# A change to a kernel

A Trainium2 kernel in Tile. Each change is traced through the code before it is run; then its result is given, and at the end why.

## The inputs

From the reference program:

~~~python
kernel_name = 'mk_conv_preact_d4_conv_nhwc16_321fe6'
~~~

The reference program's inputs, by name, type and shape:

~~~text
x: float32 [1024, 16, 16, 16]
L0_conv_core0: float32 [1, 16, 16, 16]
L0_conv_core1: float32 [16, 16, 16, 16]
L0_conv_core2: float32 [16, 16, 16, 1]
L1_conv_conv1_w: float32 [16, 1, 3, 3]
L1_conv_conv1_b: float32 [16]
L1_conv_conv2_w: float32 [16, 1, 3, 3]
L1_conv_conv2_b: float32 [16]
L1_conv_fc0_w: float32 [128, 48]
L1_conv_fc0_b: float32 [128]
L1_conv_fc1_w: float32 [16, 128]
L1_conv_fc1_b: float32 [16]
L2_conv_filters: float32 [3, 3, 16, 16]
L2_conv_bias: float32 [16]
L3_conv_conv1_w: float32 [16, 1, 3, 3]
L3_conv_conv1_b: float32 [16]
L3_conv_conv2_w: float32 [16, 1, 3, 3]
L3_conv_conv2_b: float32 [16]
L3_conv_fc0_w: float32 [128, 48]
L3_conv_fc0_b: float32 [128]
L3_conv_fc1_w: float32 [16, 128]
L3_conv_fc1_b: float32 [16]
~~~

## The kernel

This version passes the check below. Parts that the changes do not touch are left out, as marked.

~~~python
from collections import defaultdict
from contextlib import ExitStack
import concourse.bass as bass
import concourse.tile as tile
from concourse import mybir
from concourse._compat import with_exitstack
from concourse.masks import make_identity
F32 = mybir.dt.float32
BF16 = mybir.dt.bfloat16
AF = mybir.ActivationFunctionType
ALU = mybir.AluOpType
AX = mybir.AxisListType
ENG = mybir.EngineType
ORDERED = {ENG.PE, ENG.DVE, ENG.Activation, ENG.Pool, ENG.SP}
PSUM = bass.MemoryType.PSUM
B, S, C = 1024, 16, 16
P = 128
NB = 512
NCH = B // NB
NL = 32
HID = 128
GN_EPS = 1e-5
ALIVE = 0.1
TERMS = [
# ... lines 25 to 34 left out
XPATS = [(0, 1), (2, None), (None, 0), (1, 2)]
# ... lines 36 to 45 left out
    tiles = defaultdict(lambda: [None, None])
# ... lines 47 to 50 left out
TRIPLES = [
# ... lines 52 to 56 left out
NSLOT = 24
def triple(wo):
    k, w = divmod(3 * wo, S)
    if w >= S - 2:
        n = 2 if w == S - 1 else 3
        return n, 12 + 3 * n
    return w % 2, 6 * k + 3 * (w % 2)
def channel(q, k, g):
    return 12 * q + 3 * ((k - g) % 4) + k
@with_exitstack
def conv_preact_kernel(ctx: ExitStack, tc: tile.TileContext, a: dict, out: bass.AP):
    nc = tc.nc
    V, A, G, T = nc.vector, nc.scalar, nc.gpsimd, nc.tensor
    ctx.enter_context(tc.manual_schedule(engines=ORDERED))
    const = ctx.enter_context(tc.tile_pool(name="const", bufs=1))
    big = ctx.enter_context(tc.tile_pool(name="big", bufs=1))
    dram = ctx.enter_context(tc.tile_pool(name="dram", bufs=1, space=bass.MemoryType.DRAM))
    XN = [big.tile([P, NL, NB], F32, tag=f"xn{i}", name=f"xn{i}") for i in range(2)]
    xf = [
        [dram.tile([8, 4, P, NB], F32, tag=f"xf{l}_{n}", name=f"xf{l}_{n}") for n in range(NCH)]
        for l in range(5)
    ]
    xr = [dram.tile([2, S, P, NB], F32, tag=f"xr{n}", name=f"xr{n}") for n in range(NCH)]
    pool = {}
    def stage(es, sb, ps):
        for key, sizes, kw in (("sb", sb, {}), ("ps", ps, {"space": PSUM})):
            p = es.enter_context(
                tc.tile_pool(name=f"{key}{len(pool)}", bufs=1, reuse_waits="tile", **kw)
            )
            pool[key] = p, sizes
        pool[len(pool)] = None
    def work(shape, tag, name, dt=F32):
        p, sizes = pool["sb"]
        return p.tile(shape, dt, tag=tag, name=name, bufs=sizes[tag])
    def bank(shape, tag, name):
        p, sizes = pool["ps"]
        return p.tile(shape, F32, tag=tag, name=name, bufs=sizes[tag])
    def psum(shape, name):
        return bank(shape, shared[0], name)
    flip, on_vector, shared = [0], [False], ["m"]
    def evac(dst, src):
        flip[0] ^= 1
        if flip[0] and not on_vector[0]:
            A.copy(dst, src)
        else:
            V.tensor_copy(dst, src)
    ident = const.tile([P, P], F32, tag="ident", name="ident")
    make_identity(nc, ident)
    def cst(name, shape, dt=F32):
        return const.tile(shape, dt, tag=name, name=name)
# ... lines 107 to 154 left out
    def nca_weights(pre, room):
        L = {}
        fz = dram.tile([3, S + 2, HID], F32, tag=pre + "fz", name=pre + "fz")
        L["wy"] = wy = dram.tile([3, 4, 2, S, NSLOT, HID], F32, tag=pre + "wy", name=pre + "wy")
        L["pack"] = dram.tile([P, 833], F32, tag=pre + "pk", name=pre + "pk")
        flat = room.rearrange("p n b -> p (n b)")
        def tmp(rows, line, lo, n):
            return flat[0:rows, NB * line + lo : NB * line + lo + n]
        fc0n, fc1n = tmp(HID, 0, 0, 48), tmp(16, 0, 64, HID)
        ones, cb, b0 = tmp(16, 0, 192, 48), tmp(48, 0, 240, 1), tmp(HID, 0, 241, 1)
        fc0t, fcb = tmp(16, 1, 0, 3 * HID), tmp(48, 2, 0, 3 * HID)
        ind = tmp(48, 3, 0, 768).rearrange("p (s r) -> p s r", s=3)
        fs = tmp(9, 5, 0, S * HID)
        tk = tmp(9, 9, 0, 32 * len(TERMS)).rearrange("p (n c) -> p n c", c=32)
        tp = tmp(9, 14, 0, 72 * len(TERMS)).rearrange("p (n f m) -> p n f m", f=2, m=36)
        pk = tmp(P, 10, 0, 833)
        fold_e = [tmp(P, 12, 0, 2 * NB), tmp(P, 3, 0, 2 * NB)]
        zero = tmp(32, 0, 256, HID)
        def inputs():
# ... lines 174 to 180 left out
            for j in range(2):
                nc.sync.dma_start(
                    cb[16 * j + 16 : 16 * j + 32], a[pre + f"conv{j + 1}_b"].unsqueeze(1)
                )
            for m in range(8):
                nc.sync.dma_start(pk[16 * m : 16 * m + 16, 832:833], a[pre + "fc1_b"].unsqueeze(1))
            for s in range(3):
                for base, step in ((s, 1), (15 - s, -1)):
                    G.affine_select(
                        out=ind[:, s], in_=ind[:, s], pattern=[[3 * step, 256]], base=base,
                        channel_multiplier=-16 * step, compare_op=ALU.is_ge, fill=0.0,
                    )
        def dense0():
            pt = psum([16, 3, HID], pre + "pt")
            for s in range(3):
                T.transpose(pt[:, s], fc0n[:, 16 * s : 16 * s + 16], ident)
            evac(fc0t, pt.rearrange("p s k -> p (s k)"))
            nc.sync.dma_start(
                fz[:, 1 : S + 1].rearrange("s h k -> h s k"), fc0t.rearrange("p (s k) -> p s k", s=3)
            )
            nc.sync.dma_start(fz[:, 0], zero[0:3])
            nc.sync.dma_start(fz[:, S + 1], zero[0:3])
        def bias_lines():
            pf = psum([48, 3 * HID], pre + "pf")
            T.matmul(pf, ones, fc0t, start=True, stop=True)
            V.tensor_scalar(fcb, pf, cb, None, ALU.mult)
        def bias_rows():
            pb = psum([HID, 256], pre + "pb")
            for s in range(3):
                T.matmul(
                    pb, fcb[:, HID * s : HID * s + HID], ind[:, s], start=s == 0, stop=s == 2
                )
            V.tensor_scalar(pk[:, 512:768], pb, b0, None, ALU.add)
        def dense1():
            pt = psum([P, 16], pre + "pt1")
            T.transpose(pt, fc1n, ident[0:16, 0:16])
            V.memset(pk[:, 768:832], 0.0)
            for par in range(2):
                evac(pk[:, 768 + 48 * par : 784 + 48 * par], pt)
        def xpats():
            xw = pk[:, 0:512].rearrange("p (n k) -> p n k", n=4)
            V.memset(xw, 0.0)
            for n, pat in enumerate(XPATS):
                for v, s in enumerate(pat):
                    if s is not None:
                        nc.sync.dma_start(xw[16 * v : 16 * v + 16, n], fz[s, 1 : S + 1])
            for g in range(1, 4):
                nc.sync.dma_start(xw[32 * g : 32 * g + 32], xw[0:32])
            nc.sync.dma_start(L["pack"], pk)
        def taps():
            V.memset(tk, 0.0)
            for j in range(2):
                kw_kh_c = a[pre + f"conv{j + 1}_w"].rearrange("c o i j -> (o i) j c")
                for n, terms in enumerate(TERMS):
                    for s, kw in terms:
# ... lines 236 to 246 left out
        def order():
            for f in range(2):
                for k in range(3 - f):
                    for g in range(4):
# ... lines 251 to 253 left out
                        G.tensor_copy(
                            tp[:, :, f, col : col + 4 * len(qs) - 3 : 4],
                            tk[:, :, c0 : c0 + 12 * len(qs) - 11 : 12],
                        )
            for n, pats in enumerate(TRIPLES):
                for i, pat in enumerate(pats):
                    for v in range(2):
                        if pat[v] is None:
                            for s in slots(n, i):
                                nc.sync.dma_start(
# ... lines 264 to 266 left out
        def slots(n, i):
            return [6 * k + 3 * n + i for k in range(3)] if n < 2 else [12 + 3 * n + i]
        def fold(n):
            steps = []
            for f in range(2):
                uses = []
                for m, pats in enumerate(TRIPLES):
                    for i, pat in enumerate(pats):
                        over = m == 2 and i > 0 or m == 3 and i > 1
                        if over == bool(f):
                            for v in range(2):
                                if pat[v] == n:
                                    ks = range(3) if m < 2 else [m - 2]
                                    uses += zip(ks, slots(m, i), [v] * 3)
                if not uses:
                    continue
                e = fold_e[f]
                def half(a2, f=f, e=e):
                    pe = psum([P, NB], pre + "pe")
                    for hh in range(2):
                        h0 = NB * (2 * hh + a2)
                        T.matmul(
                            pe[64 * hh : 64 * hh + 36], tp[:, n, f], fs[:, h0 : h0 + NB],
                            start=True, stop=True,
                        )
                    for hh in range(2):
                        rows = slice(64 * hh, 64 * hh + 36)
                        evac(e[rows, NB * a2 : NB * a2 + NB], pe[rows])
                def send(e=e, uses=uses):
                    for k, s, v in uses:
                        for hh in range(2):
                            r0 = 64 * hh + 12 * k
                            nc.sync.dma_start(
                                wy.rearrange("q g v h s k -> v s (q g) h k")[
                                    v, s, :, 8 * hh : 8 * hh + 8
                                ],
                                e[r0 : r0 + 12].rearrange("p (h k) -> p h k", h=8),
                            )
                steps += [lambda half=half: half(0), 2, lambda half=half: half(1), 2, send]
            return steps
        steps = [inputs, 8, dense0, 4, bias_lines, 4, bias_rows, 3, dense1, 2, xpats, taps, 8, order, 4]
        return L, steps + [x for n in range(len(TERMS)) for x in fold(n) + [8]]
    conv_dram = dram.tile([P, 480], F32, tag="conv_dram", name="conv_dram")
    b2 = cst("b2", [P, 1])
    def conv_weights(room):
        flat = room.rearrange("p n b -> p (n b)")
        fn = flat[:, 0:384].rearrange("p (y w o) -> p y w o", y=3, w=8)
        hn = flat[:, 384:432].rearrange("p (y o) -> p y o", y=3)
        fw = flat[:, 512:896].rearrange("p (y w o v) -> p y w o v", y=3, w=4, v=2)
        hw = flat[:, 896:992].rearrange("p (y o v) -> p y o v", y=3, v=2)
        V.memset(flat[:, 0:432], 0.0)
        V.memset(hw, 0.0)
        f = a["L2_conv_filters"]
        with nc.allow_non_contiguous_dma(reason="weights"):
            for w in range(8):
                for kw in range(3):
                    if 0 <= w + kw - 1 < 8:
                        wi = w + kw - 1
                        nc.sync.dma_start(
                            fn[32 * (wi // 2) + wi % 2 : 32 * (wi // 2) + 32 : 2, :, w],
                            f[:, kw].rearrange("y i o -> i y o"),
                        )
            nc.sync.dma_start(hn[0:32:2], f[:, 2].rearrange("y i o -> i y o"))
            nc.sync.dma_start(hn[97:128:2], f[:, 0].rearrange("y i o -> i y o"))
            for m in range(4):
                for v in range(2):
                    nc.sync.dma_start(
                        b2[32 * m + v : 32 * m + 32 : 2], a["L2_conv_bias"].unsqueeze(1)
                    )
        def spread():
            for y in range(3):
                V.tensor_copy(fw[:, y], fn[:, y].rearrange("p (w v) o -> p w o v", v=2))
            V.tensor_copy(hw[0:32, :, :, 1], hn[0:32])
            V.tensor_copy(hw[96:128, :, :, 0], hn[96:128])
            nc.sync.dma_start(conv_dram, flat[:, 512:992])
        return spread
    g_dram = dram.tile([2, 4, S, 2 * S, 256], F32, tag="g_dram", name="g_dram")
    c_dram = dram.tile([2, 16, 896], F32, tag="c_dram", name="c_dram")
    m_dram = dram.tile([16, P, 2, NB], F32, tag="m_dram", name="m_dram")
    PRODUCTS = [
# ... lines 347 to 354 left out
    def part_tile(p):
        flat = XN[p % 2].rearrange("p n b -> p (n b)")
        x = flat[:, 0:8192].rearrange("p (b t n i) -> p b t n i", b=2, t=4, n=2)
        e = flat[:, 8192:14336].rearrange("p (k t i) -> p k t i", k=3, t=4)
        return x, e
    mr = XN[0].rearrange("p n b -> p (n b)")[:, 14336:16384].rearrange("p (k n i) -> p k n i", k=2, n=2)
    def train_setup(room):
# ... lines 362 to 376 left out
        def cores():
# ... lines 378 to 396 left out
            for a2 in range(2):
                V.memset(ra[a2], 0.0)
                for m, (terms, _, _) in enumerate(PRODUCTS):
                    what = terms.get(a2, {})
                    if len(what) == 2:
                        V.tensor_tensor(ra[a2][:, :, m], c[:, 0], c[:, 1], ALU.add)
                    for b, sign in what.items() if len(what) == 1 else ():
                        V.tensor_scalar(ra[a2][:, :, m], c[:, b], float(sign), None, ALU.mult)
                nc.sync.dma_start(c_dram[a2], ra[a2].rearrange("p s m f -> p (s m f)"))
# ... lines 406 to 411 left out
        def gs(a2, ih):
            g = work([P, 2, 2, NB], "r", "g").rearrange("p a n b -> p (a n b)")
            g = g.rearrange("p (o f) -> p o f", o=S)
            for i2 in range(0, 8, 2):
                pg = bank([P, 2, S, S], "w", "pg")
                for j in range(2):
                    T.matmul(pg[:, j], c1t[:, a2, 8 * ih + i2 + j].rearrange("p w k -> p (w k)"), c2, start=True, stop=True)
                evac(
                    g[:, :, 16 * i2 : 16 * i2 + 32].rearrange("p o (j i) -> p j o i", j=2), pg
                )
            for w in range(4):
                for v in range(2):
# ... lines 424 to 427 left out
                    )
        return [cores] + [lambda a2=a2, ih=ih: gs(a2, ih) for ih in range(2) for a2 in range(2)]
    def line_sum(parts, name, own, dear=False):
        st = {}
        def first():
            if own:
                st["t"] = parts[0]()
                return add(parts[1])()
            st["t"] = work([P, 2, NB], "t4", name)
            V.tensor_tensor(st["t"], parts[0](), parts[1](), ALU.add)
        def add(p):
            return lambda: V.tensor_tensor(st["t"], st["t"], p(), ALU.add)
        def last():
            st["s"] = work([P, NB], "s", name + "s")
            V.tensor_tensor(st["s"], st["t"][:, 0], st["t"][:, 1], ALU.add)
        x = 1.2 if dear else 0.0
        return st, [(1.2 + 2 * x, first)] + [(1.2 + x, add(p)) for p in parts[2:]] + [(0.8, last)]
    def squares(X, l0, n, on_act):
        def piece(l):
            def go():
                q = work([P, 2, NB], "t4", "sq")
                if on_act:
                    A.activation(q, X[:, l : l + 2], AF.Square)
                else:
                    V.tensor_tensor(q, X[:, l : l + 2], X[:, l : l + 2], ALU.mult)
                return q
            return go
        return [piece(l) for l in range(l0, l0 + n, 2)]
    def each(X, l0, n, m, op):
        def piece(l):
            def go():
                part = X[:, l : l + 2]
                V.tensor_tensor(part, part, m().unsqueeze(1).broadcast_to([P, 2, NB]), op)
            return (1.2, go)
        return [piece(l) for l in range(l0, l0 + n, 2)]
    def held(st, q=0):
        def copy():
            st["m", q] = work([P, NB], "s", "m")
            A.copy(st["m", q], st["p"])
        return (0, copy)
    def woven(steps, *more):
        out = []
        for i, step in enumerate(steps):
            out.append(step)
            out += [(0, x) if callable(x) else x for n, x in more if n == i + 1]
        return out
    def rstd(st, rows=slice(0, P)):
        def root():
            st["t"] = work([P, NB], "s", "t")
            A.activation(st["t"][rows], st["ve"][rows], AF.Sqrt)
        def newton():
            ve, t = st["ve"][rows], st["t"][rows]
            st["r"] = work([P, NB], "n", "r")
            r = st["r"][rows]
            V.reciprocal(r, t)
            V.tensor_tensor(t, r, r, ALU.mult)
            V.tensor_tensor(t, t, ve, ALU.mult)
            V.tensor_scalar(t, t, -0.5, 1.5, ALU.mult, ALU.add)
            V.tensor_tensor(r, r, t, ALU.mult)
        return [2, root, 3, (6, newton)]
    def norm_lines(X, on_act=True):
        parts = [lambda l=l: X[:, l : l + 2] for l in range(0, NL, 2)]
        s1, steps = line_sum(parts, "s1", False)
        s2, more = line_sum(squares(X, 0, NL, on_act), "s2", True, not on_act)
        st = {}
        def mean():
            st["p"] = psum([P, NB], "pmean")
            T.matmul(st["p"], gm_wc, s1["s"], start=True, stop=True)
        def var():
            st["v"] = psum([P, NB], "pvar")
            T.matmul(st["v"], gm_wc, s2["s"], start=True, stop=True)
        def keep():
            st["ve"] = work([P, NB], "n", "ve")
            V.tensor_scalar(st["ve"], st["v"], GN_EPS, None, ALU.add)
        steps = steps + [5, mean, 2, held(st), 2] + each(X, 0, NL, lambda: st["m", 0], ALU.subtract)
        steps += more + [5, var, 2, keep] + rstd(st)
        return steps + each(X, 0, NL, lambda: st["r"], ALU.mult)
    def parts_cw(X, on_act):
        st = {}
        N = defaultdict(list)
        for q in range(4):
            l0 = 8 * q
            parts = [lambda l=l: X[:, l : l + 2] for l in range(l0, l0 + 8, 2)]
            s1, more1 = line_sum(parts, "s1", False)
            s2, more2 = line_sum(squares(X, l0, 8, on_act), "s2", True, not on_act)
            N["sums"].append(more1)
            N["sq"].append(each(X, l0, 8, lambda q=q: st["m", q], ALU.subtract) + more2)
            rows = slice(32 * q, 32 * q + 32)
            def mean_q(s1=s1):
                st["p"] = psum([P, NB], "pmean")
                T.matmul(st["p"], gm_cw, s1["s"], start=True, stop=True)
            def var_q(rows=rows, s2=s2):
                st["v"] = psum([P, NB], "pvar")
                T.matmul(
                    st["v"][rows], gv_cw.rearrange("p f j -> p (f j)"), s2["s"],
                    start=True, stop=True,
                )
            def keep_q(rows=rows):
                if "ve" not in st:
                    st["ve"] = work([P, NB], "n", "ve")
                V.tensor_scalar(st["ve"][rows], st["v"][rows], GN_EPS, None, ALU.add)
            def spread_q(rows=rows):
                st["p"] = psum([P, NB], "pr")
                T.matmul(st["p"], sel[rows], st["r"][rows], start=True, stop=True)
            N["mean"].append(mean_q)
            N["var"].append(var_q)
            N["keep"].append(keep_q)
            N["held"].append(held(st, q))
            N["spread"].append(spread_q)
            N["mul"].append(each(X, l0, 8, lambda q=q: st["m", q], ALU.mult))
        return st, N
    def alone(N, q):
        return (
            N["sums"][q] + [3, N["mean"][q], 1, N["held"][q], 1] + N["sq"][q]
            + [3, N["var"][q], 1, N["keep"][q]]
        )
    def norm_cw(X, on_act):
        st, N = parts_cw(X, on_act)
        sums, sq, hold = N["sums"], N["sq"], N["held"]
        mean, var, keep, spread = N["mean"], N["var"], N["keep"], N["spread"]
        steps = sums[0] + woven(sums[1], (2, mean[0]), (3, hold[0])) + [1] + sq[0]
        for q in (1, 2):
            steps += woven(
                sums[q + 1], (2, var[q - 1]), (3, mean[q]), (4, keep[q - 1]), (4, hold[q])
            ) + [2] + sq[q][:4]
            if q == 1:
                steps += sq[q][4:]
        steps += woven(sq[2][4:], (2, mean[3]), (3, hold[3]))
        steps += woven(sq[3], (2, var[2]), (4, keep[2])) + [5, var[3], 2, keep[3]]
        return steps + rstd(st) + [4] + scaled(N, range(4))
    def scaled(N, qs):
        steps = [N["spread"][qs[0]], 2, N["held"][qs[0]], 2]
        for q in qs:
            mul = N["mul"][q]
            if q < qs[-1]:
                mul = woven(mul, (2, N["spread"][q + 1]), (3, N["held"][q + 1]))
            steps += mul
        return steps
    def load_wc(X, src):
        return [
            lambda wh=wh, h=h: nc.sync.dma_start(X[:, 16 * wh + h : 16 * wh + h + 2], rows_wc(src, wh, h, 2))
            for wh in range(2)
            for h in range(0, S, 2)
        ]
    def load_cw(X, src):
        return [
            lambda q=q, w=w: nc.sync.dma_start(
                X[:, 8 * q + w : 8 * q + w + 2], src[w : w + 2, q].rearrange("w p b -> p w b")
            )
            for q in range(4)
            for w in range(0, 8, 2)
        ]
    def tile_cw(t, i):
        return t[i % 8, i // 8]
    def rows_wc(t, wh, h, n=1):
        t = t[4 * wh : 4 * wh + 4].rearrange("w q (c h) b -> (w q c) h b", h=S)
        return t[:, h : h + n]
    def rows_in(t, w):
        return t[w // 2].rearrange("q (c v h) b -> v (q c) h b", v=2, h=S)[w % 2]
    def input_steps(n, tag, lag):
        st = {}
        slots = XN[1].rearrange("p n b -> p (n b)").rearrange("p (s f) -> p s f", s=8)
        X, E = part_tile(0)
        def load(half, bg):
            b0 = n * NB + bg * P
            nc.sync.dma_start(
                slots[:, 4 * half + bg],
                a["x"][b0 : b0 + P, 8 * half : 8 * half + 8].rearrange("b h w c -> b (h w c)"),
            )
        def stats(half, bg):
            if half == 0 and bg == 0:
                st["b"] = work([P, NB], "s", "bn")[:, 0:384].rearrange(
                    "p (g k f e) -> p g k f e", g=4, k=8, f=2
                )
            x = slots[:, 4 * half + bg].rearrange("p (q g i) -> p q g i", g=8, i=2)
            for g in range(8):
                V.bn_stats(st["b"][:, bg, g, half], x[:, :, g])
        def turn(h, wh):
# ... lines 606 to 609 left out
            pt = pt.rearrange("p g b -> p (g b)")
            if wh == 0 and h % 8 < 4:
                A.copy(X[:, h // 8, h % 4, 1], pt)
                if h % 4 == 3:
# ... lines 614 to 624 left out
        def small():
            t = work([P, NB], "n", "small")
            st["mv"] = t[:, 0:64].rearrange("p (g k e) -> p g k e", g=4, k=8)
            st["ve"], st["t"], st["r"] = (
                t[:, 64 + 32 * j : 96 + 32 * j].rearrange("p (g k) -> p g k", g=4) for j in range(3)
            )
            for bg in range(4):
                for g in range(8):
                    V.bn_aggr(st["mv"][:, bg, g], st["b"][:, bg, g])
            V.tensor_scalar(st["ve"], st["mv"][:, :, :, 1], GN_EPS, None, ALU.add)
            A.activation(st["t"], st["ve"], AF.Sqrt)
        def newton():
            ve, t, r = st["ve"], st["t"], st["r"]
            V.reciprocal(r, t)
            V.tensor_tensor(t, r, r, ALU.mult)
            V.tensor_tensor(t, t, ve, ALU.mult)
            V.tensor_scalar(t, t, -0.5, 1.5, ALU.mult, ALU.add)
            V.tensor_tensor(r, r, t, ALU.mult)
        def widen(k):
            st["e", k] = e = work([P, NB], "s", "wide").rearrange("p (g f) -> p g f", g=4)
            src = st["mv"][:, :, :, 0] if k == 0 else st["r"]
            for bg in range(4):
                V.tensor_copy(
                    e[:, bg].rearrange("p (w g i) -> p w g i", w=8, i=2),
                    src[:, bg].unsqueeze(1).unsqueeze(3).broadcast_to([P, 8, 8, 2]),
                )
        def spread(k):
            pt = bank([P, 4, P], tag, "ptmr")
            for bg in range(4):
                T.transpose(pt[:, bg], st["e", k][:, bg], ident)
            A.copy(mr[:, k, n], pt.rearrange("p g b -> p (g b)"))
        loads = [lambda half=half, bg=bg: load(half, bg) for half in range(2) for bg in range(4)]
        halves = []
        for half in range(2):
            steps = []
            for bg in range(4):
                steps.append((2.6, lambda half=half, bg=bg: stats(half, bg)))
            lines = [(h, wh) for wh in range(2) for h in range(8 * half, 8 * half + 8)]
            turns = [(lag, lambda h=h, wh=wh: turn(h, wh)) for h, wh in lines]
            halves.append(steps + turns if tag != "m" else [x for i in range(4) for x in [steps[i]] + turns[4 * i : 4 * i + 4]])
        tail = [(3, small), 1, (1, newton)]
        tail += [(1, lambda: widen(0)), (1, lambda: widen(1)), 1, (0, lambda: spread(0)), (0, lambda: spread(1)), 2]
        return loads, halves, tail
    def normed(p, n, src=None):
        X, E = part_tile(p)
        def op(b, t, k):
            x = X[:, b, t : t + 2, n]
            y = x if k or src is None else X[:, b, t : t + 2, src]
            m = mr[:, k, n].unsqueeze(1).broadcast_to([P, 2, NB])
            V.tensor_tensor(x, y, m, ALU.mult if k else ALU.subtract)
        return [(1.2, lambda b=b, t=t, k=k: op(b, t, k)) for b in range(2) for t in (0, 2) for k in range(2)]
    def combined(p, first):
        X, E = part_tile(p)
        def op(t, k):
            h = slice(t, t + 2)
            x = {(b, n): X[:, b, h, n] for b in range(2) for n in range(2)}
            e = [E[:, j, h] for j in range(3)]
            out, y, z, f = [
                (x[1, 0], x[1, 0], x[0, 0], ALU.subtract),
                (e[0], x[0, 0], x[1, 1], ALU.add),
                (e[2], x[1, 0], e[0], ALU.add),
                (e[1], x[0, 0], x[0, 1], ALU.add),
                (x[0, 1], x[0, 1], x[1, 1], ALU.subtract),
            ][k]
            V.tensor_tensor(out, y, z, f)
        ks = (0,) if first else (4, 1, 3, 2)
        ks = (0,) if first else (1, 3, 2, 4)
        return [(1.2, lambda t=t, k=k: op(t, k)) for k in ks for t in (0, 2)]
    def load_part(p):
        X, E = part_tile(p)
        return [
            lambda n=n, b=b: nc.sync.dma_start(
                X[:, b, :, n],
                xr[n][p // 2, 8 * b + 4 * (p % 2) : 8 * b + 4 * (p % 2) + 4].rearrange("h p b -> p h b"),
            )
            for n in range(2)
            for b in range(2)
        ]
    def part_steps(p):
        steps = load_part(p) + [10] + normed(p, 0) + normed(p, 1)
        return steps + combined(p, True) + combined(p, False)
    def output_steps(n):
        steps = []
        def load(h, st):
            st["x"] = work([P, 2, NB], "xs", "xs")
            st["o"] = work([P, 4, 2, P], "xo", "xo")
            for w in range(S):
                nc.sync.dma_start(
                    st["x"][16 * (w % 8) : 16 * (w % 8) + 16, w // 8], rows_in(xf[4][n], w)[:, h]
                )
        def turn(bg, st):
            pt = psum([P, 2, P], "ptout")
            for wh in range(2):
                T.transpose(pt[:, wh], st["x"][:, wh, bg * P : bg * P + P], ident)
            evac(st["o"][:, bg], pt)
        def store(h, st):
            nc.sync.dma_start(
                out[n * NB : n * NB + NB, h].rearrange("(g b) w c -> b g (w c)", g=4),
                st["o"].rearrange("p g w c -> p g (w c)"),
            )
        sts = [{} for _ in range(S)]
        steps += [lambda: load(0, sts[0]), 4]
        for h in range(S):
            if h + 1 < S:
                steps.append((0, lambda h=h: load(h + 1, sts[h + 1])))
            for bg in range(4):
                steps.append(lambda h=h, bg=bg: turn(bg, sts[h]))
            steps.append((0, lambda h=h: store(h, sts[h])))
        return steps
    st0 = {}
    def layer_train():
        st = st0
        phases = [(0, 0, 2), (0, 2, 7), (1, 0, 7), (2, 0, 7), (3, 0, 7)]
        units = [(ph, q, w) for ph in range(5) for q in range(4) for w in range(4)]
        def gload(u):
            if u >= len(units):
                return
            ph, q, w = units[u]
            st["g", u] = work([P, 2, P], "gq", "gq")
            nc.sync.dma_start(
                st["g", u].rearrange("p v f -> p (v f)"),
                g_dram[phases[ph][0] // 2, w, 4 * q : 4 * q + 4].rearrange("o k f -> (o k) f"),
            )
        def build(u, v):
            if u >= len(units):
                return
            p, m0, m1 = phases[units[u][0]]
            if v == 0:
                st["w", u] = work([P, 28, P], "w", "w")
            w, n = st["w", u], 4 * (m1 - m0)
            pw = [bank([P, n, S], "w", "pw") for _ in range(4)]
            for r in range(4):
                rows = slice(32 * r, 32 * r + 32)
                T.matmul(
                    pw[r], st["g", u][rows, v], st["R"][rows, p % 2, 64 * m0 : 64 * m1],
                    start=True, stop=True,
                )
            for r in range(4):
                A.copy(w[:, 0:n, 32 * r + 16 * v : 32 * r + 16 * v + 16], pw[r])
        def tiles(t, q, w):
            return t[w : w + 5 : 4, q].rearrange("w p b -> p w b")
        def place(u, n):
            ph, q, w = units[u]
            if ph == 4 and n == 0:
                return XN[0][:, 8 * q + w : 8 * q + w + 5 : 4]
            return st["r", u][:, :, n]
        def fetch(u):
            if u >= len(units):
                return
            ph, q, w = units[u]
            st["r", u] = work([P, 2, 2, NB], "r", "r0")
            if ph == 1:
                for (a2, n), j in (((1, 1), 0), ((0, 0), 1)):
                    nc.sync.dma_start(st["r", u][:, a2, n], m_dram[4 * q + w, :, j])
            for n in range(2) if ph > 1 else ():
                nc.sync.dma_start(place(u, n), tiles(xf[1][n], q, w))
        def residual(u):
            ph, q, w = units[u]
            x = st["x"] = work([P, 2, NB], "t4", "res0")
            for c in range(4):
                for v in range(2):
                    r0 = 32 * c + 16 * v
                    l0 = 16 * (2 * w + v) + 4 * q + c
                    nc.sync.dma_start(
                        x[r0 : r0 + 16], xr[ph - 2][:, :, l0].rearrange("a h b -> h a b")
                    )
        def store(u):
            ph, q, w = units[u]
            if ph == 0:
                nc.sync.dma_start(m_dram[4 * q + w], st["r", u][:, 0])
                return
            for n in range(2):
                nc.sync.dma_start(tiles(xf[1][n], q, w), place(u, n))
        def piece(u, k):
            ph, q, w = units[u]
            p, m0, m1 = phases[ph]
            def go():
                X, E = part_tile(p)
                _, what, goes = PRODUCTS[m0 + k]
                po = bank([P, NB], "o", "po0")
                for t in range(4):
                    x = E[:, what, t] if isinstance(what, int) else X[:, what[0], t, what[1]]
                    T.matmul(po, st["w", u][:, 4 * k + t], x, start=t == 0, stop=t == 3)
                if k == 0:
# ... lines 809 to 811 left out
                if k == min(2, m1 - m0 - 1):
                    build(u + 1, 1)
                    gload(u + 2)
                if k == (m1 - m0 - 1 if ph == 3 and q == w == 3 else min(2, m1 - m0 - 1)):
                    fetch(u + 1)
                if k == 1 and ph in (2, 3):
                    residual(u)
                gather(u, k, po, goes)
                if u == len(units) - 1 and k == m1 - m0 - 1:
                    store(u)
            return go
        def gather(u, k, po, goes):
# ... lines 824 to 827 left out
            r = {(a2, n): place(u, n)[:, a2] for a2 in range(2) for n in range(2)}
            if ph == 1 and k == 0:
                V.tensor_tensor(r[1, 0], r[1, 1], r[0, 0], ALU.add)
            for at, sign in goes.items():
                if ph == 1 and at == (0, 1) and k == 0:
                    A.copy(r[at], po)
                elif ph == 1 and at == (1, 1) and k == 1:
                    V.tensor_tensor(r[at], po, r[at], ALU.subtract)
                else:
                    V.tensor_tensor(r[at], r[at], po, ALU.add if sign > 0 else ALU.subtract)
            if k == 4 and ph in (2, 3):
                V.tensor_tensor(place(u, ph - 2), place(u, ph - 2), st["x"], ALU.add)
        def start():
            gload(0)
            gload(1)
            build(0, 0)
            build(0, 1)
            fetch(0)
        steps = []
        for i in range(5):
            p, m0, m1 = phases[i]
            steps.append([piece(u, k) for u in range(16 * i, 16 * i + 16) for k in range(m1 - m0)])
        return start, steps
    conv = {}
    def layer_conv(X, n):
        st = {}
        def start():
            if n == 0:
                conv["w"] = w = work([P, 480], "cv", "convw")
                nc.sync.dma_start(w, conv_dram)
                conv["fw"] = w[:, 0:384].rearrange("p (y m) -> p y m", y=3)
                conv["hw"] = w[:, 384:480].rearrange("p (y m) -> p y m", y=3)
            fetch(0)
        def fetch(h):
            for wh in range(2):
                r = st["r", wh, h] = work([P, NB], "r", "res2")
                nc.sync.dma_start(r.unsqueeze(1), rows_wc(xf[2][n], wh, h))
        def pieces(h):
            ys = [y for y in range(3) if 0 <= h + y - 1 < S]
            def inner(y):
                for wh in range(2):
                    T.matmul(
                        st["po", h][wh], conv["fw"][:, y], X[:, 16 * wh + h + y - 1],
                        start=y == ys[0], stop=y == ys[-1],
                    )
            def first():
                if h + 1 < S:
                    fetch(h + 1)
                if h > 1:
                    store(h - 2)
                st["po", h] = [bank([P, NB], "o", "po2") for _ in range(2)]
                inner(ys[0])
            def across():
                for y in ys[1:-1]:
                    inner(y)
                for y in ys:
                    for wh in range(2):
                        rows, cols = (slice(0, 32), slice(96, 128))[:: 1 - 2 * wh]
                        T.matmul(
                            st["po", h][wh][cols], conv["hw"][rows, y],
                            X[rows, 16 * (1 - wh) + h + y - 1], start=False, stop=False,
                        )
                if h > 0:
                    finish(h - 1)
            def last():
                inner(ys[-1])
                if h == S - 1:
                    finish(h)
                    store(h - 1)
                    store(h)
            return [first, across, last]
        def finish(h):
            for wh in range(2):
                r = st["r", wh, h]
                V.scalar_tensor_tensor(r, st["po", h][wh], b2, r, ALU.add, ALU.add)
        def store(h):
            for wh in range(2):
                nc.sync.dma_start(rows_wc(xf[3][n], wh, h), st["r", wh, h].unsqueeze(1))
        return start, [x for h in range(S) for x in pieces(h)]
    def layer_nca(X, n, l, L, xo=None):
        st = {}
        quads = [(q, w2, v) for q in range(4) for w2 in range(8) for v in range(2)]
        AHEAD, FAR = 2, 3
        BANKS, SKEW = 6, (0, 1, 2, 1)
        def rows_of(q, w2, v):
            return [16 * (4 * q + j) + 2 * w2 + v for j in range(4)]
        def weights(m):
            if m >= len(quads):
                return
            q, w2, v = quads[m]
            slot = triple(2 * w2 + v)[1]
            if q > 0:
                st["wq", m] = work([P, 3, HID], "wq", "wq")
                nc.sync.dma_start(
                    st["wq", m],
                    L["wy"][q - 1].rearrange("g v h s k -> (g v h) s k")[:, slot : slot + 3],
                )
        def lines(m):
            if m >= len(quads) or triple(2 * quads[m][1] + quads[m][2])[0] < 2:
                return
            nx = st["nx", m] = work([P, 2, NB], "nx", "nx")
            for r in rows_of(*quads[m]):
                tiles = row_tiles(r)
                g = tiles[0][0] % 4
                over = [t[0] % C for t in tiles if t[0] % 4 != g]
                c, n1 = over[0], len(over)
                nc.sync.dma_start(
                    nx[32 * g : 32 * g + 32, 0:n1],
                    X[32 * (c % 4) : 32 * (c % 4) + 32, 8 * (c // 4) : 8 * (c // 4) + n1],
                )
        def fetch(i):
            r = st["r", *divmod(i, 8)] = work([P, NB], "r", "res1")
            nc.sync.dma_start(r, tile_cw(xf[l][n], i))
        def start():
            st["m"] = work([P, 8, NB], "mask", "mask", BF16)
            for m in range(AHEAD):
                weights(m)
            for m in range(FAR):
                lines(m)
        def fc1(q, w2, v, hid):
            if v == 0:
                st["po"] = bank([P, NB], "o", "po1")
                if q > 0:
                    fetch(8 * q + w2)
            po = st["po"]
            for j in range(4):
                T.matmul(
                    po[32 * j : 32 * j + 32], nca["w1"][:, v], hid[j], start=v == 0, stop=v == 1
                )
            if v == 1:
                finish(q, w2, po)
        def finish(q, w2, po):
# ... lines 960 to 965 left out
            if q > 0:
                residual(q, w2)
                return
            ws = range(w2 - 1 if w2 else 0, 8 if w2 == 7 else w2)
            def masked():
                for w in ws:
                    mask(w)
                    residual(0, w)
# ... lines 974 to 976 left out
        def flags(w2):
            f = st["f", w2] = work([P, NB], "f", "flags", BF16)
            V.tensor_scalar(f[96:128], X[96:128, w2], ALIVE, None, ALU.is_gt)
        def mask(w2):
            m = st["m"][:, w2]
            cnt = []
            for rg in (slice(96, 128), slice(64, 96)):
                pc = bank([P, NB], "h", "pcnt")
                ds = [d for d in range(3) if 0 <= w2 + d - 1 < 8]
                for d in ds:
# ... lines 987 to 989 left out
                    )
                cnt.append(pc)
            V.tensor_scalar(m, cnt[0], 0.5, None, ALU.is_gt)
            V.scalar_tensor_tensor(m, cnt[1], 0.5, m, ALU.is_gt, ALU.mult)
        def residual(q, w2):
            u, r = st["u", q, w2], st["r", q, w2]
            G.tensor_tensor(u, u, st["m"][:, w2], ALU.mult)
            G.tensor_tensor(r, r, u, ALU.add)
            if xo is None:
                after(7, lambda: nc.sync.dma_start(tile_cw(xf[l + 1][n], 8 * q + w2), r))
            else:
                after(8, lambda: turn(q, w2, r))
        def turn(q, w2, r):
            pt = psum([P, 4, 4, 2, S], "ptx")
            for bg in range(4):
                T.transpose(
                    pt[:, bg].rearrange("p c v h -> p (c v h)"), r[:, bg * P : bg * P + P], ident
                )
            for v in range(2):
                evac(
                    xo[:, :, :, 2 * w2 + v, 4 * q : 4 * q + 4].rearrange("p g h c -> p g c h"),
                    pt[:, :, :, v],
                )
        later = []
        def after(n, fn):
            later.append((st["slot"] + n, fn))
        def plan():
            todo = [[] for _ in range(4)]
            for m, quad in enumerate(quads):
                for j, r in enumerate(rows_of(*quad)):
                    todo[row_tiles(r)[0][0] % 4].append((m, j, row_tiles(r)))
            left, ready = [4] * len(quads), [0.0] * len(quads)
            now, evacs, free_at, t, begun, f = [None] * 4, 0.0, [], 0, 0, 0
            while f < len(quads):
                if left[f] == 0 and ready[f] <= t:
                    yield f
                    f, t = f + 1, t + 1
                    continue
                free_at = [b for b in free_at if b > t]
                out = []
                for g in range(4):
                    if now[g] is None and todo[g] and begun >= SKEW[g] and todo[g][0][0] <= f + 2:
                        if len(free_at) + sum(x is not None for x in now) < BANKS:
                            now[g] = [*todo[g].pop(0), 0]
                    if now[g] is not None:
                        m, j, tiles, k = now[g]
                        out.append((m, j, k))
                        now[g][3] += 1
                        if k == len(tiles) - 1:
                            evacs = max(evacs, t + 1.15) + 0.75
                            free_at.append(evacs)
                            left[m], ready[m], now[g] = left[m] - 1, max(ready[m], evacs), None
                yield out
                t, begun = t + 1, begun + 1
        def step(slot):
            def go():
                t = st["slot"]
                if isinstance(slot, int):
                    q, w2, v = quads[slot]
                    fc1(q, w2, v, [st["hid", slot, j] for j in range(4)])
                else:
                    for x in slot:
                        tile_of_row(*x)
                due = [fn for n, fn in later if n <= t]
                later[:] = [x for x in later if x[0] > t]
                for fn in due:
                    fn()
                st["slot"] = t + 1
            return go
        def tile_of_row(m, j, k):
            q, w2, v = quads[m]
            r = rows_of(q, w2, v)[j]
            tiles = row_tiles(r)
            if k == 0:
                if st.setdefault("begun", -1) < m:
                    st["begun"] = m
                    weights(m + AHEAD)
                    lines(m + FAR)
                    if v == 0 and q == 0:
                        flags(w2)
                st["ph", m, j] = bank([P, NB], "h", "ph")
            ph = st["ph", m, j]
            ch, pair, pat = tiles[k]
            g = tiles[0][0] % 4
            rg = slice(32 * g, 32 * g + 32)
            if ch < C:
                w = nca["xw"][rg, XPATS.index(pat)]
            else:
                w = st["wq", m][rg, TRIPLES[triple(2 * w2 + v)[0]].index(pat)]
            x = X[rg, 8 * (ch % C // 4) + pair] if ch % 4 == g else st["nx", m][rg, pair]
            T.matmul(ph, w, x, start=k == 0, stop=k == len(tiles) - 1)
            if k == len(tiles) - 1:
                h = st["hid", m, j] = work([P, NB], "hid", "hid")
                A.activation(h, ph, AF.Relu, bias=nca["bt"][:, r : r + 1])
        def rest():
            while later:
                step([])()
        st["slot"] = 0
        return start, [step(slot) for slot in plan()] + [rest]
    def run(layer, loads=(), bg=(), lo=0.0, hi=1.0, by=0.0):
        start, main = layer
        start()
        loads, done = list(loads), 0
        bg = [b if isinstance(b, tuple) else (b, None) if not callable(b) else (1, b) for b in bg]
        total, spent, n = sum(b[0] for b in bg), 0.0, 0
        for i, step in enumerate(main):
            step()
            part = (i + 1) / len(main)
            while done < len(loads) and done < len(loads) * part / (by or 1e-9):
                loads[done]()
                done += 1
            part = (part - lo) / (hi - lo)
            while n < len(bg) and (spent < total * part or i == len(main) - 1):
                spent += bg[n][0]
                if bg[n][1] is not None:
                    bg[n][1]()
                n += 1
    def put(L):
        return lambda: nc.sync.dma_start(pack, L["pack"])
    X0, X1 = XN
    gn = dict(t4=3, s=3, n=2)
    def steps_of(*more):
        return (lambda: None), [x for m in more for x in m]
    def now(steps):
        for step in steps:
            step = step[1] if isinstance(step, tuple) else step
            if callable(step):
                step()
    L1, make1 = nca_weights("L1_conv_", X1[:, 0:16])
    L3, make3 = nca_weights("L3_conv_", X1[:, 16:32])
    with ExitStack() as es:
        stage(es, dict(gn, w=2, r=2, gq=2, R=1), dict(o=3, w=4, m=1))
        loads, halves, tail = input_steps(0, "w", 1)
        setup = train_setup(XN[0].rearrange("p n b -> p (n b)")[:, 8192:14336])
        now(loads)
        now(setup)
        now(halves[0] + halves[1] + tail)
        start, phases = layer_train()
        start()
        now(normed(0, 0, 1) + combined(0, True))
        loads, halves, tail = input_steps(1, "m", 1)
        run(
            steps_of(phases[0]), (),
            loads + [4] + halves[0] + halves[1] + tail + normed(0, 1) + combined(0, False),
        )
        run(
            steps_of(phases[1]), (),
            [lambda: conv.update(s=conv_weights(X1[:, 8:10])), 20, lambda: conv["s"]()] + make1 + make3
            + part_steps(1),
        )
        for i in (2, 3):
            run(steps_of(phases[i]), (), part_steps(i), 0.05, 0.95)
        nst, N = parts_cw(X0, True)
        for q in range(4):
            bg = alone(N, q - 1) if q else ()
            if q == 3:
                bg = bg + rstd(nst, slice(0, 96)) + [3] + scaled(N, range(3))
            run(steps_of(phases[4][28 * q : 28 * q + 28]), [put(L1)] if q == 3 else (), bg, 0.08, 0.95)
    nst.clear()
    last = alone(N, 3) + rstd(nst, slice(96, 128)) + [3] + scaled(N, [3])
    nca_sb = dict(t4=2, s=3, n=2, wq=5, mask=1, f=5, hid=8, u=2, r=4, nx=1)
    nca_ps = dict(h=6, o=2)
    conv_sb, conv_ps = dict(gn, s=3, r=8, cv=1), dict(o=6, m=2)
    on_vector[0] = True
    with ExitStack() as es:
        shared[0] = "o"
        stage(es, nca_sb, nca_ps)
        run(layer_nca(X0, 0, 1, L1), load_cw(X1, xf[1][1]), last + norm_cw(X1, False), 0.01, by=0.3)
        run(
            layer_nca(X1, 1, 1, L1), load_wc(X0, xf[2][0]), norm_lines(X0, False), 0.2, by=0.3
        )
    with ExitStack() as es:
        shared[0] = "m"
        stage(es, conv_sb, conv_ps)
        run(layer_conv(X0, 0), load_wc(X1, xf[2][1]), norm_lines(X1), 0.15, 0.97, by=0.2)
        run(
            layer_conv(X1, 1), [put(L3)] + load_cw(X0, xf[3][0]), norm_cw(X0, True), 0.15, 0.97, by=0.2
        )
    with ExitStack() as es:
        shared[0] = "o"
        stage(es, nca_sb, nca_ps)
        run(layer_nca(X0, 0, 3, L3), load_cw(X1, xf[3][1]), norm_cw(X1, False), 0.2, by=0.3)
    with ExitStack() as es:
        stage(es, dict(nca_sb, xs=2, xo=2), nca_ps)
        xo = X0.rearrange("p n b -> p (n b)").rearrange("p (g h w c) -> p g h w c", g=4, h=S, w=S)
        run(layer_nca(X1, 1, 3, L3, xo), (), output_steps(0))
        for h in range(0, S, 8):
            for g in range(4):
                b0 = NB + g * P
                nc.sync.dma_start(
                    out[b0 : b0 + P, h : h + 8].rearrange("b h w c -> b (h w c)"),
                    xo[:, g, h : h + 8].rearrange("p h w c -> p (h w c)"),
                )
_INS = ["x", "L0_conv_core0", "L0_conv_core1", "L0_conv_core2"]
for _l in ("L1_conv_", "L3_conv_"):
    _INS += [_l + n for n in ("conv1_w", "conv1_b", "conv2_w", "conv2_b", "fc0_w", "fc0_b", "fc1_w", "fc1_b")]
_INS += ["L2_conv_filters", "L2_conv_bias"]
def kernel(**inputs):
    import numpy as _np
    import concourse.bacc as _bacc
    from concourse.bass_utils import run_bass_kernel_spmd as _run
    nc = _bacc.Bacc("TRN2", target_bir_lowering=False, num_devices=1)
    arrays, args = {}, {}
    for name in _INS:
        v = _np.ascontiguousarray(inputs[name])
        arrays[f"in_{name}_dram"] = v
        args[name] = nc.dram_tensor(
            f"in_{name}_dram", v.shape, mybir.dt.from_np(v.dtype), kind="ExternalInput"
        ).ap()
    out = nc.dram_tensor("out_0_dram", (B, S, S, C), F32, kind="ExternalOutput").ap()
    with tile.TileContext(nc) as tc:
        conv_preact_kernel(tc, args, out)
    r = _run(nc, [arrays], core_ids=[0])
    return r.results[0]["out_0_dram"]
~~~

## The check

Each version is built for the chip and then run in the instruction-level simulator with its race detector on. The run must end, and the outputs must be finite and agree with the reference within bounds. A version can fail by a data race, a semaphore race, a deadlock, NaN or inf, wrong values, a read of memory that it has not written, or a refusal by the build. The simulator fills memory that was never written with NaN and refuses most reads of bytes that still belong to an earlier tile. Tile gives a tile its slot at its first write; tiles of one tag take their slots in the order in which the code first writes them, while other ready work may be reordered; a deadlock over slots is found when the kernel is built. The race detector takes semaphore waits and drains, with what follows from them, as order. Queue order serves between TensorE's matmuls and transposes, except in the row-tile case below; on another engine it does not order a compute instruction's write after an earlier compute instruction's read, whatever the distance. It also counts as data races, when nothing orders them, two engines on one PSUM bank and 32-partition quadrant, reads included; two matmuls from different row tiles of one tiling mode into one bank and quadrant; and two Pool instructions in which different Q7 cores both read or both write the same 16 partitions, the cores being counted from each operand's start partition. A wait on an engine's compute instruction covers its earlier compute instructions. Most reads of SBUF or PSUM bytes last written under another tensor's name are refused, padding included.

## Change 1, to the kernel above

~~~diff
--- before.py
+++ after.py
@@ -548,7 +548,7 @@
         steps = sums[0] + woven(sums[1], (2, mean[0]), (3, hold[0])) + [1] + sq[0]
         for q in (1, 2):
             steps += woven(
-                sums[q + 1], (2, var[q - 1]), (3, mean[q]), (4, keep[q - 1]), (4, hold[q])
+                sums[q + 1], (1, var[q - 1]), (3, keep[q - 1]), (3, mean[q]), (4, hold[q])
             ) + [2] + sq[q][:4]
             if q == 1:
                 steps += sq[q][4:]
@@ -1086,24 +1086,27 @@
                 step([])()
         st["slot"] = 0
         return start, [step(slot) for slot in plan()] + [rest]
-    def run(layer, loads=(), bg=(), lo=0.0, hi=1.0, by=0.0):
+    def run(layer, loads, *spans, by=0.0):
         start, main = layer
         start()
         loads, done = list(loads), 0
-        bg = [b if isinstance(b, tuple) else (b, None) if not callable(b) else (1, b) for b in bg]
-        total, spent, n = sum(b[0] for b in bg), 0.0, 0
+        todo = []
+        for bg, lo, hi in spans:
+            bg = [b if isinstance(b, tuple) else (b, None) if not callable(b) else (1, b) for b in bg]
+            at, total = 0.0, sum(b[0] for b in bg)
+            for us, step in bg:
+                todo.append((lo + (hi - lo) * at / total, step))
+                at += us
         for i, step in enumerate(main):
             step()
             part = (i + 1) / len(main)
             while done < len(loads) and done < len(loads) * part / (by or 1e-9):
                 loads[done]()
                 done += 1
-            part = (part - lo) / (hi - lo)
-            while n < len(bg) and (spent < total * part or i == len(main) - 1):
-                spent += bg[n][0]
-                if bg[n][1] is not None:
-                    bg[n][1]()
-                n += 1
+            while todo and (todo[0][0] < part or i == len(main) - 1):
+                step = todo.pop(0)[1]
+                if step is not None:
+                    step()
     def put(L):
         return lambda: nc.sync.dma_start(pack, L["pack"])
     X0, X1 = XN
@@ -1130,21 +1133,23 @@
         loads, halves, tail = input_steps(1, "m", 1)
         run(
             steps_of(phases[0]), (),
-            loads + [4] + halves[0] + halves[1] + tail + normed(0, 1) + combined(0, False),
+            (loads + [4] + halves[0] + halves[1] + tail + normed(0, 1) + combined(0, False), 0.0, 1.0),
         )
         run(
             steps_of(phases[1]), (),
-            [lambda: conv.update(s=conv_weights(X1[:, 8:10])), 20, lambda: conv["s"]()] + make1 + make3
-            + part_steps(1),
+            (
+                [lambda: conv.update(s=conv_weights(X1[:, 8:10])), 20, lambda: conv["s"]()]
+                + make1 + make3 + part_steps(1), 0.0, 1.0,
+            ),
         )
         for i in (2, 3):
-            run(steps_of(phases[i]), (), part_steps(i), 0.05, 0.95)
+            run(steps_of(phases[i]), (), (part_steps(i), 0.05, 0.95))
         nst, N = parts_cw(X0, True)
         for q in range(4):
             bg = alone(N, q - 1) if q else ()
             if q == 3:
                 bg = bg + rstd(nst, slice(0, 96)) + [3] + scaled(N, range(3))
-            run(steps_of(phases[4][28 * q : 28 * q + 28]), [put(L1)] if q == 3 else (), bg, 0.08, 0.95)
+            run(steps_of(phases[4][28 * q : 28 * q + 28]), [put(L1)] if q == 3 else (), (bg, 0.08, 0.95))
     nst.clear()
     last = alone(N, 3) + rstd(nst, slice(96, 128)) + [3] + scaled(N, [3])
     nca_sb = dict(t4=2, s=3, n=2, wq=5, mask=1, f=5, hid=8, u=2, r=4, nx=1)
@@ -1154,25 +1159,28 @@
     with ExitStack() as es:
         shared[0] = "o"
         stage(es, nca_sb, nca_ps)
-        run(layer_nca(X0, 0, 1, L1), load_cw(X1, xf[1][1]), last + norm_cw(X1, False), 0.01, by=0.3)
         run(
-            layer_nca(X1, 1, 1, L1), load_wc(X0, xf[2][0]), norm_lines(X0, False), 0.2, by=0.3
+            layer_nca(X0, 0, 1, L1), load_cw(X1, xf[1][1]), (last, 0.0, 0.18),
+            (norm_cw(X1, False), 0.21, 1.0), by=0.3,
+        )
+        run(
+            layer_nca(X1, 1, 1, L1), load_wc(X0, xf[2][0]), (norm_lines(X0, False), 0.2, 1.0), by=0.3
         )
     with ExitStack() as es:
         shared[0] = "m"
         stage(es, conv_sb, conv_ps)
-        run(layer_conv(X0, 0), load_wc(X1, xf[2][1]), norm_lines(X1), 0.15, 0.97, by=0.2)
+        run(layer_conv(X0, 0), load_wc(X1, xf[2][1]), (norm_lines(X1), 0.15, 0.97), by=0.2)
         run(
-            layer_conv(X1, 1), [put(L3)] + load_cw(X0, xf[3][0]), norm_cw(X0, True), 0.15, 0.97, by=0.2
+            layer_conv(X1, 1), [put(L3)] + load_cw(X0, xf[3][0]), (norm_cw(X0, True), 0.15, 0.97), by=0.2
         )
     with ExitStack() as es:
         shared[0] = "o"
         stage(es, nca_sb, nca_ps)
-        run(layer_nca(X0, 0, 3, L3), load_cw(X1, xf[3][1]), norm_cw(X1, False), 0.2, by=0.3)
+        run(layer_nca(X0, 0, 3, L3), load_cw(X1, xf[3][1]), (norm_cw(X1, False), 0.2, 1.0), by=0.3)
     with ExitStack() as es:
         stage(es, dict(nca_sb, xs=2, xo=2), nca_ps)
         xo = X0.rearrange("p n b -> p (n b)").rearrange("p (g h w c) -> p g h w c", g=4, h=S, w=S)
-        run(layer_nca(X1, 1, 3, L3, xo), (), output_steps(0))
+        run(layer_nca(X1, 1, 3, L3, xo), (), (output_steps(0), 0.0, 1.0))
         for h in range(0, S, 8):
             for g in range(4):
                 b0 = NB + g * P
~~~

### Trace

1. The diff, hunk by hunk.
 - `norm_cw`: moves `var[q-1]` from after step 2 to after step 1 of `sums[q+1]`, `keep[q-1]` from 4 to 3, and lists it before `mean[q]`. It touches the PSUM tag behind `psum` ("o" or "m"), and tags "s" and "n".
 - `run`: signature `(layer, loads, *spans, by=0.0)`, with a prebuilt `todo` of (position, step).
 - Calls in the training layer: rewritten as spans with the same limits.
 - First NCA call: `last` gets 0.0–0.18 and `norm_cw(X1, False)` gets 0.21–1.0, in place of one list over 0.01–1.0. This moves accesses to X0 lines 24–31 and to X1.
 - The remaining calls: same limits, new form.
 The bodies of gather, finish (part), row_tiles and mask are partly left out; none of them is edited.

2. Is the new `run` equal to the old one for a single span? The old one issued a step when `spent < total * part`, with `part = (part - lo) / (hi - lo)` and `spent` taken before the step's own weight. The new one issues when `lo + (hi - lo) * at / total < part`, with `at` also taken before `at += us`. These are the same inequality. The flush at `i == len(main) - 1` is in both. Numbers become `(b, None)`, callables weight 1, tuples stay. Only a rounding tie could move a step by one main step.

3. Can `at / total` divide by zero? In phase 4, q = 0, `bg` is `()`. The inner loop has no trip, so no division happens. Every other list has positive weights. The inner `step = todo.pop(0)[1]` overwrites the main loop's variable only after `step()` has been called, and `enumerate` rebinds it. All calls pass `by` by keyword and each span as a 3-tuple, so no old positional `lo` remains.

4. `woven` positions. `sums[q+1]` comes from four parts: first, add, add, last, four steps. Old order: first, add, var, add, mean, last, keep, hold. New order: first, var, add, add, keep, mean, last, hold. At n = 3 the `more` tuples are walked in written order, so keep precedes mean.

5. Does `var[q-1]` find its operand? For q = 1, `var[0]` reads `s2["s"]` of quarter 0, written by the last step of `sq[0]`, which was appended whole before. For q = 2, `var[1]` reads the result of `sq[1]`; `[:4]` and then `[4:]` are both appended when `q == 1`. `mean[1]` reads the result of `sums[1]` and `mean[2]` that of `sums[2]`, each complete one pass earlier. The closures bind s1 and s2 by default argument. PE may stall longer at var, since one vector step fewer separates it from its input, but that input is earlier in program order.

6. Does `keep` still read the right bank? `keep_q` reads `st["v"]` and `mean_q` writes `st["p"]`, under different keys. var[q-1] is followed by keep[q-1] before the next var sets `st["v"]`. `hold[q]` follows mean[q] with no other writer of `st["p"]` between. `ve` is created in keep[0] and each quarter writes its own 32 rows; all four are written before `root`.

7. Could PSUM slots deadlock under "o" with `o=2`? A po1 tile lives from `v == 0` to `finish` at `v == 1`, so it takes one slot. Background tiles in the new order for q = 1: pvar from var[0] to keep[0], then pmean from mean[1] to hold[1]; they never overlap. q = 2 is the same. Elsewhere: mean[0] to hold[0], mean[3] to hold[3], var[2] to keep[2], var[3] to keep[3], and spread to held one at a time. One background tile plus one po1 is two. The old order held pvar and pmean together between mean and keep, so the change lowers pressure.

8. Would a strict rotation of slots change that? A pvar held for long would then block a second po1. The var-to-keep distance is two adds, 2.4 units. Weights: `last` totals 50.4 (10.4 sums and mean, 9.2 sq, 6 var and keep, 12 rstd, 3, 9.8 scaled). `norm_cw(X1, False)` totals 23.8 + 20.4 + 11.2 + 9.2 + 14 + 9 + 12 + 4 + 24.2 = 127.8. Over 0.79 that is about 162 units per layer, so 2.4 units is 1.5 % of the layer. There are 32 po1 tiles, about 3 % each. At most one po1 starts in that window on average, and its slot is the other one. The unchanged `5, var[3], 2, keep[3]` has a comparable span of 3 units. The exact slot trips need row_tiles, which is left out.

9. Tag "s" (3 buffers) in the new order: s1s0, m0, s1s1, s2s0, then in q = 1 s1s2 and m1. When s1s2 is first written (last), var[0] has read s2s0, mean[1] has read s1s1, and m0 ended in `sq[0]`; three slots are releasable. m1 and s2s1 follow. q = 2: s1s3 comes after var[1] and mean[2], then m2, s2s2. m3 is first written after mean[3]. The order of first writes is the old one. The readers var and keep move earlier; mean stays before last. Tag "n" has ve and r, as before. The "t4" tile of sums spans no other "t4" tile.

10. First NCA call, X0. Its main steps read X0 while `last` normalises lines 24–31 in place, so a main read placed before the multiply would take raw data. A step of `last` at weight w was at 0.01 + w/180 and is now at w/280. That is earlier for every w, with the end at 0.18 instead of about 0.29. Every read placed after the old multiply stays after the new one. The unseen row_tiles decides which reads those are, but no write of X0 moves later.

11. X1 in that call. `load_cw` gives 16 loads, `done < 16 * part / 0.3`, issued before the background in each main step. `norm_cw` starts at 0.21 against about 0.29. At 0.21 at least 11 loads are placed, lines 0–21. sums[0] needs lines 0–7; sums[1], from 0.21 + 4.4/162 = 0.237, needs 8–15. sums[2] needs 16–23 from 0.21 + 23.8/162 = 0.357, and all 16 loads are placed by 0.3. sums[3] comes later still. No line is normalised before its load in program order.

12. Do the two spans mix? Positions of `last` stay below 0.18, those of norm_cw start at 0.21, and `todo` is popped in order. `last` uses `nst`, cleared before; norm_cw has its own `st`. The "n" tiles of `last` (ve, r) end at its spread, before norm_cw's keep[0]. Its m in "s" ends at its final multiply, before s1s0.

13. Other `norm_cw` callers. In the convolution stage `m=2` serves only the background, with one tile live. In the L3 stage with `o=2`, step 7 applies; the loads end at 0.3 and the span (0.2, 1.0) is as before.

14. PSUM engine conflicts: var writes its own tile and bank, vector reads it in keep, and mean takes another tile whose slot waits on its last reader. The Trainium skill, on its PSUM page, puts the hazard at bank and quadrant; here each reuse passes through the reader's release, which Tile turns into a wait. No new operand, dtype or shape appears.

15. Weighing. No certain fault was found. The riskiest new access is norm_cw's earlier read of X1 at 0.21 while the loads still run; it closes on `len(loads) * part / (by or 1e-9)` with by = 0.3. The remaining risk is a slot-order surprise under tag "o" from shifted background timing. The forecast is a pass.

Verdict before the run: it passes the check (chance of passing: 89 in 100).

### Result

The version passed the check. It also gave the right result on a Trainium2 chip.

## Why change 1 passed

A near version deadlocked:

~~~text
DeadlockException: Deadlock detected!
Tile wq_8856 (needed by I-8857, InstDMACopy from kernel.py::921) is waiting for a slot of tag 'wq' (without tag= or offset=, a tile's tag is its name) of pool 'sb3' (bufs=5); all of that tag's slots are held by wq_8669, wq_8700, wq_8746, wq_8775, wq_8816.
Tile pmean_8800 (needed by I-8801, InstMatmult from kernel.py::518) is waiting for a slot of tag 'o' of pool 'ps3' (bufs=2); all of that tag's slots are held by po1_8758, pvar_8790.
If the tiles on a line above must be live at the same time, raise bufs= for their tag or give some of them another tag.
  line 1208, in kernel: with tile.TileContext(nc) as tc:
~~~

From that version to this one:

~~~diff
--- before.py
+++ after.py
@@ -549,5 +549,5 @@
         for q in (1, 2):
             steps += woven(
-                sums[q + 1], (2, var[q - 1]), (3, mean[q]), (4, keep[q - 1]), (4, hold[q])
+                sums[q + 1], (1, var[q - 1]), (3, keep[q - 1]), (3, mean[q]), (4, hold[q])
             ) + [2] + sq[q][:4]
             if q == 1:
~~~

The easiest place to break is the two-slot PSUM tag "o" in the NCA stage, shared by `po1` and the background. A `po1` tile opens with `fc1` at `v == 0` and is freed by `finish` after the `v == 1` matmuls.

The near version had the new spans but the old weave: `(2, var[q - 1])`, `(3, mean[q])`, `(4, keep[q - 1])`. `pmean` was therefore first written while `pvar` was unread. The message shows this: `pmean_8800` waits, with "o" held by `po1_8758` and `pvar_8790`.

The likely cycle is as follows. The closing `fc1` matmuls sit behind the `pmean` matmul on TensorE, and `keep` sits behind `finish`, or work depending on it, on VectorE. The message does not name these, and the body of `finish` is left out. The `wq` wait is probably a consequence, since the readers of `wq` are also on TensorE.

Now `(3, keep[q - 1]), (3, mean[q])` issues the read of `pvar` before `pmean` needs a slot. In program order, one background tile and one `po1` are the most alive. The rule comes from the message and the code. The kernel before the change had the old weave and passed. Its background placement over 0.01–1.0 likely kept a closing `fc1` and its `finish` from falling between the `pmean` matmul and `keep`.

The trace in hindsight. Step 7 decided it: "The old order held pvar and pmean together between mean and keep", and with `po1` that made three tiles for two slots. The totals 50.4, 127.8, 280 and 162 recount correctly, and no conclusion of a step is false. Four details are loose. Step 3 says that every other list has positive weights, but `held` steps weigh 0, and only the totals are positive. Step 9 lists `s2s2` before `m3`, but `woven(sq[2][4:], (2, mean[3]), (3, hold[3]))` writes `m3` first. Step 9 also counts keep among the readers of tag "s", but keep reads `st["v"]` in PSUM. Step 11's "at least 11 loads" is a loose bound: 16 * 0.21 / 0.3 = 11.2, so 12 loads are issued, lines 0–23. Step 8's average-timing argument proves no absence of a cycle; step 7's program-order count does that. Step 15 ranked the X1 read as riskiest, while the near run points to the "o" slots. Steps 8 and 10 leaned on the left-out `row_tiles`. The pass settles the doubt about slots under "o".

To carry over. When background steps are re-spaced around a main loop that shares a two-slot PSUM tag, count the tiles open in program order at each first write. Put the read that frees one background tile before the first write of the next.
